# A change to a kernel

A Trainium2 kernel in raw Bass. Each change is traced through the code before it is run; then its result is given, and at the end why.

## The inputs

From the reference program:

~~~python
kernel_name = 'mk_adj_resnorm_d2_adj_512_899bd4'
~~~

The reference program's inputs, by name, type and shape:

~~~text
x: float32 [32, 512, 512]
adj: float32 [512, 512]
L0_gnn_weight: float32 [512, 512]
L0_gnn_bias: float32 [512]
L1_gnn_w_qkv: float32 [512, 1536]
L1_gnn_w_proj: float32 [512, 512]
L1_gnn_b_proj: float32 [512]
L1_gnn_ln_gamma: float32 [512]
L1_gnn_ln_beta: float32 [512]
~~~

## The kernel

This version passes the check below. Parts that the changes do not touch are left out, as marked.

~~~python
from contextlib import ExitStack
import concourse.bass as bass
from concourse import mybir
F32 = mybir.dt.float32
F32R = mybir.dt.float32r
BF16 = mybir.dt.bfloat16
ALU = mybir.AluOpType
ACT = mybir.ActivationFunctionType
P = 128
EPS = 1e-5
MASKED = -1.0e30
def graph_layers(nc, x, adj, w0, b0, wqkv, wproj, bproj, gamma, beta, out):
    B, N, D = x.shape
    T = N // P
    HEAD = 64
    PAIRS = D // (2 * HEAD)
    SCALE = float(HEAD) ** -0.5
    assert N == 512 and D == 512 and T == 4 and PAIRS == 4
# ... lines 19 to 25 left out
    with ExitStack() as whole:
        def keep(name, shape, dt):
            return whole.enter_context(nc.sbuf_tensor(name, shape, dt))
        w_hi = keep("w_hi", [P, 4, T, D], F32R)
        w_lo = keep("w_lo", [P, 4, T, D], F32R)
        mask_bias = keep("mask_bias", [P, T, N], BF16)
# ... lines 32 to 39 left out
        psum = [whole.enter_context(nc.psum_tensor(f"bank{i}", [P, 512], F32)) for i in range(8)]
# ... lines 41 to 45 left out
        with ExitStack() as first:
            def sb(name, shape, dt):
                return first.enter_context(nc.sbuf_tensor(name, shape, dt))
            def sem(name):
                return first.enter_context(nc.semaphore(name))
# ... lines 51 to 86 left out
            with nc.Block() as block:
# ... lines 88 to 105 left out
                def _(pe):
                    pe.wait_ge(ident_made, 2)
                    pe.wait_ge(adj_loaded, 16)
                    for m in range(T):
                        for n in range(T):
                            last = pe.transpose(psum[m][:, n * P:(n + 1) * P], adj_in[:, n, m * P:(m + 1) * P],
                                                ident[:])
                        last.then_inc(adj_turned, 1)
                @block.scalar
                def _(act):
                    for m in range(T):
                        act.wait_ge(adj_turned, m + 1)
                        act.activation(adjt_hi[:, m, :], psum[m][:], ACT.Copy).then_inc(adjt_hi_made, 1)
                @block.vector
                def _(dve):
                    dve.wait_ge(adj_loaded, 16)
                    dve.tensor_scalar(mask_bias[:], adj_in[:], 0.0, MASKED, ALU.is_equal, ALU.mult)
                    for m in range(T):
                        dve.wait_ge(adjt_hi_made, m + 1)
                        dve.tensor_tensor(adjt_lo[:, m, :], psum[m][:], f32(adjt_hi[:, m, :]), ALU.subtract)\
# ... lines 126 to 149 left out
            yz_bank = psum[0:4]
            turn_bank = psum[4:6]
            with nc.Block() as block:
                @block.sync
                def _(sp):
# ... lines 155 to 169 left out
                    def batch(b, first=False, last=False):
                        if not last:
# ... lines 172 to 176 left out
                        if isinstance(b, int) and b < 2:
                            more_w(4 + 8 * b)
                        if last:
# ... lines 180 to 185 left out
                        if isinstance(b, int) and b == 0:
# ... lines 187 to 191 left out
                    batch(B - 1, last=True)
# ... lines 193 to 199 left out
                def _(pool):
# ... lines 201 to 205 left out
                    def add_b0(b, j):
                        pool.wait_ge(xlo_made, b * 4 + (j + 1))
                        if not (isinstance(b, int) and b == 0):
                            pool.wait_ge(res_made, b * 4 + (j - 3))
                        pool.tensor_tensor(xb[:, j, :], x_in[:, j, :], b0_row[:], ALU.add).then_inc(xb_made, 1)
                    def batch(b, first=False, last=False):
                        for j in range(T):
# ... lines 213 to 215 left out
                            if not last:
# ... lines 217 to 226 left out
                    batch(B - 1, last=True)
                @block.tensor
                def _(pe):
                    def y(b, j, first=False):
# ... lines 231 to 234 left out
                        for a, c in ((x_hi, adjt_hi), (x_hi, adjt_lo), (x_lo, adjt_hi)):
                            if j == 0 and c is adjt_hi:
                                pe.wait_ge(xhi_made if a is x_hi else xlo_made, b * 4 + 4)
                            for m in range(T):
                                last = pe.matmul(bank[:], a[:, m, j * P:(j + 1) * P], c[:, m, :],
                                                 start=n == 0, stop=n == 11)
                                n += 1
                        last.then_inc(yz_done, 1)
                    def z(b, j):
                        bank = yz_bank[j]
                        if isinstance(b, int) and b == 0 and j == 0:
                            pe.wait_ge(w0lo_made, T)
                        for m in range(T):
                            if j == 0:
                                pe.wait_ge(ylo_made, b * 4 + (m + 1))
                            for i, (a, c) in enumerate(((yt_hi, w0_hi), (yt_hi, w0_lo), (yt_lo, w0_hi))):
                                last = pe.matmul(bank[:], a[:, m, j * P:(j + 1) * P], c[:, m, :],
                                                 start=m == 0 and i == 0, stop=m == 3 and i == 2)
                        last.then_inc(yz_done, 1)
                    def turn(b, j, free=True):
# ... lines 255 to 257 left out
                        for d in range(T):
                            last = pe.transpose(turn_bank[j % 2][:, d * P:(d + 1) * P], u[:, j, d * P:(d + 1) * P],
                                                ident[:])
                        last.then_inc(u_turned, 1)
# ... lines 262 to 282 left out
                def _(act):
# ... lines 284 to 290 left out
                    def normalise(b, j):
                        act.wait_ge(shift_made, b * 4 + (j + 1))
                        act.activation(u[:, j, :], res[:, j % 2, :], ACT.Identity, bias=shift[:, j:j + 1],
                                       scale=rstd[:, j:j + 1]).then_inc(u_made, 1)
                    def ut_hi_part(b, j):
                        act.wait_ge(u_turned, b * 4 + (j + 1))
                        if not (isinstance(b, int) and b == 0):
# ... lines 298 to 305 left out
                    def w_hi_part(b, g):
                        if isinstance(b, int) and b < 2:
# ... lines 308 to 311 left out
                    def batch(b, first=False, last=False):
# ... lines 313 to 317 left out
                        if not last:
# ... lines 319 to 322 left out
                        normalise(b, 0)
                        w_hi_part(b, 4)
                        normalise(b, 1)
                        ut_hi_part(b, 0)
                        w_hi_part(b, 5)
                        normalise(b, 2)
                        ut_hi_part(b, 1)
                        w_hi_part(b, 6)
                        normalise(b, 3)
# ... lines 332 to 338 left out
                    batch(B - 1, last=True)
# ... lines 340 to 342 left out
                def _(dve):
# ... lines 344 to 380 left out
                    def w_lo_part(b, g):
                        if isinstance(b, int) and b < 2:
# ... lines 383 to 386 left out
                    def batch(b, first=False, last=False):
# ... lines 388 to 392 left out
                        if not last:
# ... lines 394 to 396 left out
                        if not last:
# ... lines 398 to 400 left out
                        if not last:
# ... lines 402 to 407 left out
                        w_lo_part(b, 5)
                        row_stats(b, 3)
                        ut_lo_part(b, 1)
                        row_shift(b, 3)
                        w_lo_part(b, 6)
                        w_lo_part(b, 7)
                    for m in range(T):
                        x_lo_part(0, m)
                    w0_lo_part()
                    batch(0, first=True)
                    batch(1)
                    with dve.Fori(2, B - 1, 1) as b:
                        batch(b)
                    batch(B - 1, last=True)
                    ut_lo_part(B - 1, 2)
                    ut_lo_part(B - 1, 3)
        with ExitStack() as second:
            def sb(name, shape, dt):
                return second.enter_context(nc.sbuf_tensor(name, shape, dt))
            def sem(name):
                return second.enter_context(nc.semaphore(name))
            q_hi = sb("q_hi", [P, PAIRS, N], F32R)
            q_lo = sb("q_lo", [P, PAIRS, N], F32R)
            k_hi = sb("k_hi", [P, PAIRS, N], F32R)
            k_lo = sb("k_lo", [P, PAIRS, N], F32R)
            v = sb("v", [P, T, 2 * PAIRS, 2, HEAD], F32R)
            probs = sb("probs", [P, 2, 2, N], F32)
            pt_hi = sb("pt_hi", [P, 2, T, N], F32R)
            pt_lo = sb("pt_lo", [P, 2, T, N], F32R)
            ot_hi = sb("ot_hi", [P, PAIRS, N], F32R)
            ot_lo = sb("ot_lo", [P, PAIRS, N], F32R)
            ot = sb("ot", [P, N], F32)
            o = sb("o", [P, T, D], F32)
            t = sb("t", [P, D], F32)
            ub = sb("ub_row", [P, D], F32)
            bias_row = sb("bias_row", [P, 4, 2], F32)
            sums = sb("sums", [P, 4, 2], F32)
            inv_sums = sb("inv_sums", [P, 4, 2], F32)
            stats = sb("o_stats", [P, T, 2, 6], F32)
            mean_var = sb("o_mean_var", [P, T, 2, 2], F32)
# ... lines 448 to 454 stand in the diff
            max_found = sem("max_found")
            exp_made = sem("exp_made")
            inv_made = sem("inv_made")
            probs_made = sem("probs_made")
            probs_turned = sem("probs_turned")
            pthi_made = sem("pthi_made")
            ptlo_made = sem("ptlo_made")
            pv_done = sem("pv_done")
            ot_half = sem("ot_half")
            ot_summed = sem("ot_summed")
            othi_made = sem("othi_made")
            otlo_made = sem("otlo_made")
            qk_done = sem("qk_done")
            qkhi_made = sem("qkhi_made")
            qklo_made = sem("qklo_made")
            v_done = sem("v_done")
            vhi_made = sem("vhi_made")
            vlo_made = sem("vlo_made")
            proj_done = sem("proj_done")
            o_made = sem("o_made")
            stats_made = [sem(f"o_stats_made{i}") for i in range(2)]
            mean_made = [sem(f"o_mean_made{i}") for i in range(2)]
            eps_added = [sem(f"o_eps_added{i}") for i in range(2)]
            rstd_made = [sem(f"o_rstd_made{i}") for i in range(2)]
            shift_made = sem("o_shift_made")
            gamma_done = sem("gamma_done")
            o_added = sem("o_added")
            u_loaded = sem("u_loaded")
            last_u_loaded = sem("last_u_loaded")
            u_added = sem("u_added")
# ... lines 485 to 491 stand in the diff
                    return probs[:, n // 2, n % 2, :], f32(xt_lo[:, n, :])
# ... lines 493 to 502 stand in the diff
                @block.sync
                def _(sp):
                    def load_xt(b):
                        sp.wait_ge(v_done, b * 4)
                        load_u_turned(sp, b)
                    def load_ub(b, n, loaded=u_loaded):
                        sp.dma_start(rows_of(b, n)[1], ub_dram[b - 1, n * P:(n + 1) * P, :]).then_inc(loaded, 16)
                    def finish(b, last=False):
                        for n in range(T):
                            sp.wait_ge(y_made, b * 4 + (n - 3))
                            if not last and not (isinstance(b, int) and b == B - 1 and n == T - 1):
                                load_ub(b + (n + 1) // T, (n + 1) % T)
                            sp.dma_start(out[b - 1, n * P:(n + 1) * P, :], o[:, n, :]).then_inc(y_stored, 16)
                    load_ub(1, 0)
                    load_xt(1)
                    with sp.Fori(1, B - 1, 1) as b:
                        load_xt(b + 1)
                        finish(b)
                    sp.wait_ge(v_done, B * 4)
                    for n in range(T):
                        load_ub(B, n, last_u_loaded)
                    finish(B - 1)
                    finish(B, last=True)
                    sp.wait_ge(y_stored, 64 * B)
                @block.gpsimd
                def _(pool):
                    def normalise(b, k):
                        pool.wait_ge(inv_made, b * STEPS + (k + 1))
                        strip, rest = slice(0, STRIP), slice(STRIP, N)
                        pool.tensor_tensor(probs[:, k % 2, 0, strip], probs[:, k % 2, 0, strip],
                                           inv_sums[:, k % 4, 0:1].to_broadcast((P, STRIP)), ALU.mult)
                        for a, cols in ((0, rest), (1, slice(0, N))):
                            pool.tensor_scalar(probs[:, k % 2, a, cols], probs[:, k % 2, a, cols],
                                               inv_sums[:, k % 4, a:a + 1], 0.0, ALU.mult, ALU.add)\
                                .then_inc(probs_made, 1)
                    def power(b, n, i):
                        pool.wait_ge(eps_added[i], b * 4 + (n - 3))
                        pool.tensor_tensor(rstd[:, n, i:i + 1], var_eps[:, n, i:i + 1], half_neg[:], ALU.pow)\
                            .then_inc(rstd_made[i], 1)
                    def add_ub(b, n):
                        if isinstance(b, int) and b == B:
                            pool.wait_ge(last_u_loaded, 64)
                        else:
                            pool.wait_ge(u_loaded, b * 64 + 16 * (n - 3))
                        pool.wait_ge(o_added, b * 4 + (n - 3))
                        t_row, ub_row = rows_of(b, n)
                        pool.tensor_tensor(t_row, t_row, ub_row, ALU.add).then_inc(u_added, 1)
                    def batch(b, last_part=True, more=True):
# ... lines 551 to 563 stand in the diff
                    batch(B - 1, more=False)
                    for i in range(T + 3):
                        if i < T:
                            power(B, i, 0)
                        if 0 <= i - 1 < T:
                            add_ub(B, i - 1)
                        if 0 <= i - 2 < T:
                            power(B, i - 2, 1)
                @block.tensor
                def _(pe):
                    def scores(b, k):
                        pair, n = k // T % PAIRS, k % T
                        if n == 0:
# ... lines 577 to 613 stand in the diff
                            if g == 0:
                                pe.wait_ge(xt_loaded, b * 128 + 128)
                            if g % 12 == 0:
                                if i >= 2:
                                    pe.wait_ge(qklo_made, b * 8 + (i - 1))
                                elif not begin and isinstance(b, int) and b == 1:
                                    pe.wait_ge(vlo_made, 3 + i)
                                elif not begin:
                                    pe.wait_ge(o_made, b * 4 + (i - 5))
                            pair, w = i // 2, i % 2
                            a, c = ((w_hi, xt_hi), (w_hi, xt_lo), (w_lo, xt_hi))[s]
                            last = pe.matmul(g_bank[i % 2][:], a[:, w, m, pair * P:(pair + 1) * P], c[:, m, :],
                                             start=g % 12 == 0, stop=g % 12 == 11)
                            if g % 12 == 11:
                                last.then_inc(qk_done, 1)
                    def v_matmuls(b, first, count):
                        for g in range(first, first + count):
                            n, (m, s) = g // 12, divmod(g % 12, 3)
                            if g % 12 == 0:
                                if n < 2:
                                    pe.wait_ge(qklo_made, b * 8 + (7 + n))
                                else:
                                    pe.wait_ge(vlo_made, b * 4 + (n - 1))
                            a, c = ((xt_hi, w_hi), (xt_hi, w_lo), (xt_lo, w_hi))[s]
                            last = pe.matmul(g_bank[n % 2][:], a[:, m, n * P:(n + 1) * P], c[:, 2, m, :],
                                             start=g % 12 == 0, stop=g % 12 == 11)
                            if g % 12 == 11:
                                last.then_inc(v_done, 1)
                    def project(b, first, count):
                        for g in range(first, first + count):
                            n, (p, s) = g // 12, divmod(g % 12, 3)
                            if g % 12 == 0:
                                if n >= 2:
                                    pe.wait_ge(o_made, b * 4 + (n - 5))
                                elif isinstance(b, int) and b == B:
                                    pe.wait_ge(o_made, 4 * (B - 1) + n - 1)
                                else:
                                    pe.wait_ge(vlo_made, b * 4 + (3 + n))
                            if n == 0 and s == 0 and p >= PAIRS - 2:
                                pe.wait_ge(otlo_made, b * 4 + (p - 3))
                            a, c = ((ot_hi, w_hi), (ot_hi, w_lo), (ot_lo, w_hi))[s]
                            last = pe.matmul(g_bank[n % 2][:], a[:, p, n * P:(n + 1) * P], c[:, 3, p, :],
                                             start=g % 12 == 0, stop=g % 12 == 11)
                            if g % 12 == 11:
# ... lines 658 to 675 stand in the diff
                    batch(0, last_part=False)
                    with pe.Fori(1, B - 1, 1) as b:
                        batch(b)
                    batch(B - 1, more=False)
                    project(B, 0, 48)
                @block.scalar
                def _(act):
                    def exponent(b, k):
                        for a in range(2):
                            act.wait_ge(max_found, b * 32 + (2 * k + a + 1))
                            act.activation(probs[:, k % 2, a, :], probs[:, k % 2, a, :], ACT.Exp,
                                           bias=bias_row[:, k % 4, a:a + 1], scale=-1.0,
                                           accum_out=sums[:, k % 4, a:a + 1]).then_inc(exp_made, 1)
                    def pt_hi_part(b, k):
                        n = k % T
                        for a in range(2):
                            act.wait_ge(probs_turned, b * 32 + (2 * k + a + 1))
                            act.activation(pt_hi[:, a, :, n * P:(n + 1) * P],
                                           t_bank[a][:].rearrange("p (m n) -> p m n", m=T), ACT.Copy)\
                                .then_inc(pthi_made, 1)
                    def qk_hi_part(b, i):
                        act.wait_ge(qk_done, b * 8 + (i + 1))
                        act.activation((q_hi, k_hi)[i % 2][:, i // 2, :], g_bank[i % 2][:], ACT.Copy)\
                            .then_inc(qkhi_made, 1)
                    def v_hi_part(b, n):
                        act.wait_ge(v_done, b * 4 + (n + 1))
                        act.activation(v[:, n, :, 0, :], g_bank[n % 2][:].rearrange("p (h d) -> p h d", d=HEAD),
                                       ACT.Copy).then_inc(vhi_made, 1)
                    def ot_halves(b, p):
                        act.wait_ge(pv_done, b * 8 + (2 * p + 1))
                        if not (isinstance(b, int) and b * PAIRS + p == 0):
                            act.wait_ge(otlo_made, b * 4 + p)
                        act.activation(ot[0:HEAD, :], o_bank[0][HEAD:P, :], ACT.Copy).then_inc(ot_half, 1)
                        act.wait_ge(pv_done, b * 8 + (2 * p + 2))
                        act.activation(ot[HEAD:P, :], o_bank[1][0:HEAD, :], ACT.Copy).then_inc(ot_half, 1)
                    def ot_hi_part(b, p):
                        act.wait_ge(ot_summed, b * 8 + (2 * p + 2))
                        if p == 0 and not (isinstance(b, int) and b == 0):
                            act.wait_ge(proj_done, b * 4)
                        act.activation(ot_hi[:, p, :], ot[:], ACT.Copy).then_inc(othi_made, 1)
                    def result(b, n):
                        act.wait_ge(shift_made, b * 4 + (n - 3))
                        act.activation(o[:, n, :], rows_of(b, n)[0], ACT.Identity, bias=shift[:, n:n + 1],
                                       scale=rstd[:, n, 1:2]).then_inc(y_made, 1)
                    def unit_hi(b, k, i, more):
                        if k // T == 0:
                            v_hi_part(b, i)
                        elif k // T >= 2 and more:
# ... lines 724 to 743 stand in the diff
                    exponent(0, 1)
                    batch(0, last_part=False)
# ... lines 746 to 773 stand in the diff
                        dve.wait_ge(qkhi_made, b * 8 + (i + 1))
                        hi, lo = ((q_hi, q_lo), (k_hi, k_lo))[i % 2]
                        dve.tensor_tensor(lo[:, i // 2, :], g_bank[i % 2][:], f32(hi[:, i // 2, :]), ALU.subtract)\
                            .then_inc(qklo_made, 1)
                    def v_lo_part(b, n):
                        dve.wait_ge(vhi_made, b * 4 + (n + 1))
                        dve.tensor_tensor(v[:, n, :, 1, :], g_bank[n % 2][:].rearrange("p (h d) -> p h d", d=HEAD),
                                          f32(v[:, n, :, 0, :]), ALU.subtract).then_inc(vlo_made, 1)
                    def ot_sum(b, p):
                        for a in range(2):
                            dve.wait_ge(ot_half, b * 8 + (2 * p + a + 1))
                            h = slice(a * HEAD, (a + 1) * HEAD)
                            dve.tensor_tensor(ot[h, :], o_bank[a][h, :], ot[h, :], ALU.add).then_inc(ot_summed, 1)
                    def ot_lo_part(b, p):
                        dve.wait_ge(othi_made, b * 4 + (p + 1))
                        dve.tensor_tensor(ot_lo[:, p, :], ot[:], f32(ot_hi[:, p, :]), ALU.subtract)\
                            .then_inc(otlo_made, 1)
                    def statistics(b, n, i, rows_of):
                        dve.bn_stats(stats[:, n, i, :], rows_of).then_inc(stats_made[i], 1)
                        dve.wait_ge(stats_made[i], 1)
                        dve.wait_ge(stats_made[i], b * 4 + (n - 3))
                        dve.bn_aggr(mean_var[:, n, i, :], stats[:, n, i, :]).then_inc(mean_made[i], 1)
                        dve.wait_ge(mean_made[i], b * 4 + (n - 3))
                        dve.tensor_scalar(var_eps[:, n, i:i + 1], mean_var[:, n, i, 1:2], EPS, None, ALU.add)\
                            .then_inc(eps_added[i], 1)
                    def row_shift(b, n):
                        dve.wait_ge(rstd_made[1], b * 4 + (n - 3))
                        dve.tensor_scalar(shift[:, n:n + 1], mean_var[:, n, 1, 0:1], rstd[:, n, 1:2], -1.0,
                                          ALU.mult, ALU.mult).then_inc(shift_made, 1)
                    def add_bproj(b, n):
                        dve.wait_ge(proj_done, b * 4 + (n - 3))
                        if n == 0 and not (isinstance(b, int) and b == 1):
                            dve.wait_ge(y_stored, b * 64 - 64)
                        dve.tensor_tensor(o[:, n, :], g_bank[n % 2][:], bproj_row[:], ALU.add).then_inc(o_made, 1)
                    def first_statistics(b, n):
                        dve.wait_ge(o_made, b * 4 + (n - 3))
                        statistics(b, n, 0, o[:, n, :])
                    def add_layernorm(b, n):
                        t_row = rows_of(b, n)[0]
                        if not (isinstance(b, int) and (b == B or (b == 1 and n == 0))):
                            dve.wait_ge(y_made, b * 4 + (n - 4))
                        dve.scalar_tensor_tensor(out=t_row, in0=o[:, n, :], scalar=mean_var[:, n, 0, 0:1],
                                                 in1=gamma_row[:], op0=ALU.subtract, op1=ALU.mult)\
                            .then_inc(gamma_done, 1)
                        dve.wait_ge(rstd_made[0], b * 4 + (n - 3))
                        dve.wait_ge(gamma_done, b * 4 + (n - 3))
                        dve.scalar_tensor_tensor(out=t_row, in0=t_row, scalar=rstd[:, n, 0:1], in1=o[:, n, :],
                                                 op0=ALU.mult, op1=ALU.add).then_inc(o_added, 1)
                    def last_statistics(b, n):
                        dve.wait_ge(u_added, b * 4 + (n - 3))
                        statistics(b, n, 1, rows_of(b, n)[0])
                    def unit_lo(b, k, i, more):
                        if k // T == 0:
                            v_lo_part(b, i)
                        elif k // T >= 2 and more:
                            qk_lo_part(b + 1, (k // T - 2) * 4 + i)
# ... lines 830 to 872 stand in the diff
                            add_bproj(B, i)
                            first_statistics(B, i)
                        if 0 <= i - 1 < T:
                            add_layernorm(B, i - 1)
                        if 0 <= i - 2 < T:
                            last_statistics(B, i - 2)
                        if 0 <= i - 3 < T:
                            row_shift(B, i - 3)
_INS = ["x", "adj", "L0_gnn_weight", "L0_gnn_bias", "L1_gnn_w_qkv", "L1_gnn_w_proj", "L1_gnn_b_proj",
        "L1_gnn_ln_gamma", "L1_gnn_ln_beta"]
def kernel(**inputs):
    import numpy as _np
    import concourse.bacc as _bacc
    from concourse import mybir as _mybir
    from concourse.bass_utils import run_bass_kernel_spmd as _run
    nc = _bacc.Bacc("TRN2", target_bir_lowering=False, num_devices=1)
    arrays, args = {}, []
    for name in _INS:
        a = _np.ascontiguousarray(inputs[name])
        arrays[f"in_{name}_dram"] = a
        args.append(nc.dram_tensor(f"in_{name}_dram", a.shape, _mybir.dt.from_np(a.dtype), kind="ExternalInput").ap())
    shape = arrays["in_x_dram"].shape
    out = nc.dram_tensor("out_0_dram", shape, _mybir.dt.float32, kind="ExternalOutput").ap()
    graph_layers(nc, *args, out)
    r = _run(nc, [arrays], core_ids=[0])
    return r.results[0]["out_0_dram"]
~~~

## The check

Each version is built for the chip and then run in the instruction-level simulator with its race detector on. The run must end, and the outputs must be finite and agree with the reference within bounds. A version can fail by a data race, a semaphore race, a deadlock, NaN or inf, wrong values, a read of memory that it has not written, or a refusal by the build. The simulator fills memory that was never written with NaN and refuses most reads of bytes that still belong to an earlier tile.

## Change 1, to the kernel above

~~~diff
--- before.py
+++ after.py
@@ -448,7 +448,8 @@
             var_eps = sb("o_var_eps", [P, T, 2], F32)
             rstd = sb("o_rstd", [P, T, 2], F32)
             shift = sb("o_shift", [P, T], F32)
-            s_bank, t_bank, o_bank, g_bank = psum[0:2], psum[2:4], psum[4:6], psum[6:8]
+            s_bank, t_bank, g_bank = (psum[0:2], psum[2:4]), psum[4:6], psum[6:8]
+            o_bank = t_bank
             STEPS = PAIRS * T
             STRIP = 32
             scores_made = sem("scores_made")
@@ -485,7 +486,10 @@
             y_made = sem("y_made")
             y_stored = sem("y_stored")
             O_STEP = [4, 5, 6, 7]
-            LN_STEP = [7, 9, 11, 13]
+            LN_STEP = [6, 8, 10, 12]
+            FILL = [12, 18, 12, 6]
+            BEFORE = [sum(FILL[:n]) for n in range(T)]
+            assert sum(FILL) == 48
             assert LN_STEP[-1] + 2 < STEPS
             def rows_of(b, n):
                 if isinstance(b, int) and b == B:
@@ -493,10 +497,10 @@
                 return t[:], ub[:]
             def row_at(k, steps):
                 return steps.index(k) if k in steps else None
-            def output_at(b, k, j):
-                if j == 2 and k == 6:
-                    return None
-                if k % T == j or (j == 2 and k == 7):
+            def output_at(b, k):
+                if k == T - 1 + T:
+                    return (b, 0)
+                if k % T == 1 and k != 1 + T:
                     return (b - 1, PAIRS - 1) if k < T else (b, k // T - 1)
                 return None
             with nc.Block() as block:
@@ -551,13 +555,14 @@
                         for k in range(STEPS):
                             if last_part and row_at(k - 2, LN_STEP) is not None:
                                 power(b, row_at(k - 2, LN_STEP), 1)
-                            if k + 1 < STEPS or more:
-                                normalise(b, k + 1)
+                            if k + 2 < STEPS or more:
+                                normalise(b, k + 2)
                             if last_part and row_at(k - 1, LN_STEP) is not None:
                                 add_ub(b, row_at(k - 1, LN_STEP))
                             if last_part and row_at(k, O_STEP) is not None:
                                 power(b, row_at(k, O_STEP), 0)
                     normalise(0, 0)
+                    normalise(0, 1)
                     batch(0, last_part=False)
                     with pool.Fori(1, B - 1, 1) as b:
                         batch(b)
@@ -577,37 +582,40 @@
                             pe.wait_ge(qklo_made, (b + k // STEPS) * 8 + (2 * pair + 2))
                         parts = ((q_hi, k_hi), (q_hi, k_lo), (q_lo, k_hi))
                         for a in range(2):
-                            if not (isinstance(b, int) and b * STEPS + k == 0):
-                                pe.wait_ge(max_found, b * 32 + (2 * k + a - 1))
+                            if not (isinstance(b, int) and b * STEPS + k < 2):
+                                pe.wait_ge(max_found, b * 32 + (2 * k + a - 3))
                         for i, (l, r) in enumerate(parts):
                             for a in range(2):
                                 h = slice(a * HEAD, (a + 1) * HEAD)
-                                last = pe.matmul(s_bank[a][:], l[h, pair, n * P:(n + 1) * P], r[h, pair, :],
+                                last = pe.matmul(s_bank[k % 2][a][:], l[h, pair, n * P:(n + 1) * P], r[h, pair, :],
                                                  start=i == 0, stop=i == 2)
                                 if i == 2:
                                     last.then_inc(scores_made, 1)
                     def turn(b, k):
                         for a in range(2):
                             pe.wait_ge(probs_made, b * 32 + (2 * k + a + 1))
-                            if not (isinstance(b, int) and b * STEPS + k == 0):
+                            if k % T:
                                 pe.wait_ge(ptlo_made, b * 32 + (2 * k + a - 1))
+                            elif not (isinstance(b, int) and b * STEPS + k == 0):
+                                pe.wait_ge(ot_summed, b * 8 + (k // 2 + a - 1))
                             for m in range(T):
                                 last = pe.transpose(t_bank[a][:, m * P:(m + 1) * P],
                                                     probs[:, k % 2, a, m * P:(m + 1) * P], ident[:])
                             last.then_inc(probs_turned, 1)
                     def attend_v(b, p):
-                        for a in range(2):
-                            pe.wait_ge(ptlo_made, b * 32 + (8 * p + 7 + a))
-                            if a == 0:
+                        for keys in ((0, 1, 2), (3,)):
+                            for a in range(2):
+                                if 0 in keys:
+                                    pe.wait_ge(ptlo_made, b * 32 + (8 * p + 7 + a))
                                 if p == 0:
-                                    pe.wait_ge(vlo_made, b * 4 + 4)
-                                if not (isinstance(b, int) and b * PAIRS + p == 0):
-                                    pe.wait_ge(ot_summed, b * 8 + 2 * p)
-                            for m in range(T):
-                                w = v[:, m, 2 * p + a, :, :].rearrange("p s d -> p (s d)")
-                                pe.matmul(o_bank[a][:], w, pt_hi[:, a, m, :], start=m == 0, stop=False)
-                                last = pe.matmul(o_bank[a][:], w, pt_lo[:, a, m, :], start=False, stop=m == T - 1)
-                            last.then_inc(pv_done, 1)
+                                    pe.wait_ge(vlo_made, b * 4 + keys[-1] + 1)
+                                for m in keys:
+                                    w = v[:, m, 2 * p + a, :, :].rearrange("p s d -> p (s d)")
+                                    pe.matmul(o_bank[a][:], w, pt_hi[:, a, m, :], start=m == 0, stop=False)
+                                    last = pe.matmul(o_bank[a][:], w, pt_lo[:, a, m, :], start=False,
+                                                     stop=m == T - 1)
+                                if 3 in keys:
+                                    last.then_inc(pv_done, 1)
                     def qk_matmuls(b, first, count, begin=False):
                         for g in range(first, first + count):
                             i, (m, s) = g // 12, divmod(g % 12, 3)
@@ -658,18 +666,19 @@
                                 last.then_inc(proj_done, 1)
                     def batch(b, last_part=True, more=True):
                         for k in range(STEPS):
+                            group, part = divmod(k, T)
+                            if k % 2 == 0 and (k + 2 < STEPS or more):
+                                scores(b, k + 2)
+                                scores(b, k + 3)
                             turn(b, k)
-                            if k + 2 < STEPS or more:
-                                scores(b, k + 2)
-                            group, part = divmod(k, T)
+                            if group == 0:
+                                v_matmuls(b, BEFORE[part], FILL[part])
+                            elif group == 1 and last_part:
+                                project(b, BEFORE[part], FILL[part])
+                            elif group >= 2 and more:
+                                qk_matmuls(b + 1, 48 * (group - 2) + BEFORE[part], FILL[part])
                             if part == T - 1:
                                 attend_v(b, group)
-                            elif group == 0:
-                                v_matmuls(b, 16 * part, 16)
-                            elif group == 1 and last_part:
-                                project(b, 16 * part, 16)
-                            elif group >= 2 and more:
-                                qk_matmuls(b + 1, 48 * (group - 2) + 16 * part, 16)
                     qk_matmuls(0, 0, 96, begin=True)
                     scores(0, 0)
                     scores(0, 1)
@@ -724,20 +733,16 @@
                             qk_hi_part(b + 1, (k // T - 2) * 4 + i)
                     def batch(b, last_part=True, more=True):
                         for k in range(STEPS):
-                            if k == 3:
-                                unit_hi(b, k, 3, more)
                             pt_hi_part(b, k)
-                            if k % T == 3 and k > 3:
-                                unit_hi(b, k, 3, more)
                             if last_part and row_at(k - 2, LN_STEP) is not None:
                                 result(b, row_at(k - 2, LN_STEP))
-                            for j, stage_of in ((0, ot_halves), (2, ot_hi_part)):
-                                if output_at(b, k, j) and (last_part or k >= T):
-                                    stage_of(*output_at(b, k, j))
                             if k + 2 < STEPS or more:
                                 exponent(b, k + 2)
-                            if k % T < 3:
-                                unit_hi(b, k, k % T, more)
+                            unit_hi(b, k, k % T, more)
+                            if output_at(b, k) and (last_part or k >= T):
+                                ot_hi_part(*output_at(b, k))
+                            if k % T == T - 1:
+                                ot_halves(b, k // T)
                     for i in range(2 * PAIRS):
                         qk_hi_part(0, i)
                     exponent(0, 0)
@@ -746,28 +751,24 @@
                     with act.Fori(1, B - 1, 1) as b:
                         batch(b)
                     batch(B - 1, more=False)
-                    ot_halves(B - 1, PAIRS - 1)
                     ot_hi_part(B - 1, PAIRS - 1)
                     for n in range(T):
                         result(B, n)
                 @block.vector
                 def _(dve):
-                    def masked_max(b, k, waited=False):
-                        if not waited:
-                            dve.wait_ge(scores_made, b * 32 + (2 * k + 2))
+                    def masked_max(b, k):
                         for a in range(2):
-                            dve.tensor_tensor_reduce(probs[:, k % 2, a, :], s_bank[a][:], mask_bias[:, k % T, :],
+                            dve.wait_ge(scores_made, b * 32 + (2 * k + a + 1))
+                            dve.tensor_tensor_reduce(probs[:, k % 2, a, :], s_bank[k % 2][a][:], mask_bias[:, k % T, :],
                                                      -SCALE, 3.0e38, ALU.add, ALU.min,
                                                      bias_row[:, k % 4, a:a + 1]).then_inc(max_found, 1)
                     def inverse(b, k):
                         dve.wait_ge(exp_made, b * 32 + (2 * k + 2))
                         dve.reciprocal(inv_sums[:, k % 4, :], sums[:, k % 4, :]).then_inc(inv_made, 1)
-                    def pt_lo_part(b, k, scores_too):
+                    def pt_lo_part(b, k):
                         cols = slice(k % T * P, (k % T + 1) * P)
                         for a in range(2):
                             dve.wait_ge(pthi_made, b * 32 + (2 * k + a + 1))
-                            if a == 1 and scores_too:
-                                dve.wait_ge(scores_made, b * 32 + (2 * k + 6))
                             dve.tensor_tensor(pt_lo[:, a, :, cols], t_bank[a][:].rearrange("p (m n) -> p m n", m=T),
                                               f32(pt_hi[:, a, :, cols]), ALU.subtract).then_inc(ptlo_made, 1)
                     def qk_lo_part(b, i):
@@ -830,43 +831,39 @@
                     def batch(b, last_part=True, more=True):
                         for k in range(STEPS):
                             ahead = k + 2 < STEPS or more
-                            if k + 1 < STEPS or more:
-                                inverse(b, k + 1)
-                            if k % T in (1, 2):
+                            if k % T:
                                 unit_lo(b, k, k % T - 1, more)
-                            elif k == 3:
-                                unit_lo(b, k, 3, more)
-                            if last_part and k == O_STEP[3]:
-                                add_bproj(b, 3)
-                            pt_lo_part(b, k, ahead)
+                            pt_lo_part(b, k)
                             if last_part and row_at(k - 2, LN_STEP) is not None:
                                 row_shift(b, row_at(k - 2, LN_STEP))
                             if ahead:
-                                masked_max(b, k + 2, waited=True)
-                            for j, stage_of in ((1, ot_sum), (2, ot_lo_part)):
-                                if output_at(b, k, j) and (last_part or k >= T):
-                                    stage_of(*output_at(b, k, j))
-                            if last_part and row_at(k, O_STEP) is not None:
-                                if k != O_STEP[3]:
-                                    add_bproj(b, row_at(k, O_STEP))
-                                first_statistics(b, row_at(k, O_STEP))
+                                masked_max(b, k + 2)
                             if last_part and row_at(k - 1, LN_STEP) is not None:
                                 last_statistics(b, row_at(k - 1, LN_STEP))
+                            if last_part and row_at(k, O_STEP) is not None:
+                                add_bproj(b, row_at(k, O_STEP))
+                                first_statistics(b, row_at(k, O_STEP))
                             if last_part and row_at(k, LN_STEP) is not None:
                                 add_layernorm(b, row_at(k, LN_STEP))
-                            if k % T == 2 or (k % T == 3 and k > 3):
-                                unit_lo(b, k, k % T, more)
+                            if k % T == T - 1:
+                                unit_lo(b, k, T - 1, more)
+                            if ahead:
+                                inverse(b, k + 2)
+                            if output_at(b, k) and (last_part or k >= T):
+                                ot_lo_part(*output_at(b, k))
+                            if k % T == T - 1:
+                                ot_sum(b, k // T)
                     for i in range(2 * PAIRS):
                         qk_lo_part(0, i)
                     masked_max(0, 0)
                     masked_max(0, 1)
                     inverse(0, 0)
+                    inverse(0, 1)
                     batch(0, last_part=False)
                     batch(1)
                     with dve.Fori(2, B - 1, 1) as b:
                         batch(b)
                     batch(B - 1, more=False)
-                    ot_sum(B - 1, PAIRS - 1)
                     ot_lo_part(B - 1, PAIRS - 1)
                     for i in range(T + 3):
                         if i < T:
~~~

### Trace

1. Hunks in diff order.
- Banks: `s_bank` becomes two pairs, psum 0-1 and 2-3; `t_bank` is psum 4-5; `g_bank` stays 6-7; `o_bank` aliases `t_bank`.
- Tables: `LN_STEP` becomes [6, 8, 10, 12]; `FILL`, `BEFORE` are new; `output_at` loses `j`.
- Pool: `normalise(b, k + 2)` instead of k+1, plus a `normalise(0, 1)` prologue.
- PE: `scores` waits on `max_found` two steps back; `turn` waits on `ot_summed` when k % 4 == 0; `attend_v` is split by keys; scores are issued in pairs at even k; fills are 12, 18, 12, 6.
- ACT: order becomes `pt_hi_part`, `result`, `exponent`, `unit_hi`, `ot_hi_part`, `ot_halves`.
- DVE: `masked_max` waits per half; `pt_lo_part` loses a wait; `inverse(b, k + 1)` at the top of the step becomes `inverse(b, k + 2)` near its end; `last_statistics` comes before `add_bproj`.

2. Score banks. Can PE overwrite scores still being read? `scores(b, k)` waits for `max_found` at `b * 32 + (2 * k + a - 3)`. For b=0, k=2, a=0 that is 1, the reduce of step 0 half 0, on the same bank `s_bank[0][0]`. For k=3, a=1 it is 4, step 1 half 1. The skip `b * STEPS + k < 2` covers only the first use of each pair. At even k, `scores(k + 3)` needs `masked_max(k + 1)`, issued in DVE step k-1, whose inputs PE supplied by step k-1. No cycle here.

3. Shared `t_bank`/`o_bank`. `attend_v(p)` first writes bank a after `ptlo_made` reaches 8p+7+a, the last read of the turned strip for step 4p+3. Turn 4 then waits `ot_summed` at 8b+1 for bank 0 and 8b+2 for bank 1. `ot_sum` half 0 follows `ot_half` 1, so both reads of bank 0 are over by then; half 1 likewise. The two accumulations interleave in different banks, so the rule in the Trainium skill's PSUM page that one `first_mm` clears its own bank's bits does no harm.

4. Fills. `BEFORE` is [0, 12, 30, 42], so groups 0, 1, 2, 3 end at g=11, 23, 35, 47, in parts 0, 1, 2, 3. Group n=2 starts at g=24 in part 1 and for v waits `vlo_made` 4b+1. `v_lo_part(0)` is at the top of DVE step 1, before `pt_lo_part(1)`, with its ACT half in step 0: satisfiable. For `project`, g=24 at k=5 waits `o_made` 4b-3, produced by `add_bproj(b, 0)` in DVE step 4. g=36 at k=6 needs `add_bproj(b, 1)` from step 5. Both are satisfiable.

5. Output staging. `output_at` gives (b-1, 3) at k=1, (b, 0) at k=7, (b, 1) at 9, (b, 2) at 13. At k=7 ACT runs `ot_hi_part(b, 0)` and then `ot_halves(b, 1)`, which waits `otlo_made` 4b+1; DVE runs `ot_lo_part(b, 0)` before `ot_sum(b, 1)`. `proj_done` 4b comes from part 3, before `attend_v(1)`. The order is consistent.

6. Softmax pipeline in batch 0. Prologue inverses are 0 and 1; DVE step k then issues `inverse(k + 2)`. Pool step k waits `inv_made` at `b * STEPS + (k + 3)`, exactly that inverse. With `last_part=False` the Pool step holds only `normalise`. PE `turn(k)` needs `normalise(k)`, from Pool step k-2. The buffer `probs[:, k % 2]` is rewritten by `masked_max(k + 2)` only after `pt_lo_part(k)` has waited through `pthi_made` and hence `probs_turned`. Batch 0 runs on.

7. Layer norm in batch 1, the first with `last_part`. Does `inverse(b, k + 2)` behind `last_statistics` interact with Pool's order? Pool step k, in program order: `power(…, 1)` for LN row k-2, `normalise(b, k + 2)`, `add_ub` for LN row k-1, `power(…, 0)` for O row k.
DVE step k: `pt_lo_part`, `row_shift`, `masked_max(k + 2)`, `last_statistics` for LN row k-1, `add_bproj`, `first_statistics`, `add_layernorm`, `inverse(b, k + 2)`.

8. Steps 4 to 6 by hand, b=1. k=4: DVE gives `add_bproj(1, 0)`, its statistics and then `inverse(1, 6)`; Pool normalises 6, then `power(1, 0, 0)`. k=5 is alike for row 1. k=6: DVE reaches `add_layernorm(1, 0)`, which waits `rstd_made[0]` >= 1, supplied by Pool step 4. It then increments `o_added` to 1, and `inverse(1, 8)` raises `inv_made` to 25 (inverses 0 to 24 counted over both batches). Pool finishes `normalise(1, 8)`.

9. Step 7, b=1. Row 0 has LN_STEP 6, so k-1 matches.
- DVE runs `last_statistics(1, 0)`, whose first line is `dve.wait_ge(u_added, b * 4 + (n - 3))`, that is u_added >= 1.
- The only increment of `u_added` is in `add_ub`. `add_ub(1, 0)` is in Pool step 7, after `normalise(1, 9)`.
- `normalise(1, 9)` begins with `pool.wait_ge(inv_made, b * STEPS + (k + 1))` = 16 + 10 = 26.
- The 26th increment is `inverse(1, 9)`, at the end of DVE step 7, behind the blocked `last_statistics(1, 0)`.
DVE waits for Pool and Pool for DVE. Both queues execute in order: the Trainium skill's PSUM page calls the VectorE and GpSimdE queues strict FIFO, so nothing slips past.

10. Could another count save it? `u_added` starts the block with no earlier `add_ub`, since batch 0 has no last part. `inv_made` stands at 25: two from the prologue, sixteen from batch 0, seven from steps 0 to 6 of batch 1. In the old text `inverse(b, k + 1)` led the DVE step, so `normalise(b, k + 1)` could always go ahead of `add_ub`; `normalise(b, k + 2)` in the same place needs an inverse that stands behind `last_statistics`. The final tail after the loops is never reached.

11. Remaining places. `power(…, 1)` stands before `normalise` and so is not part of the cycle. Operands such as `s_bank[k % 2][a][:]` are one PSUM input and one SBUF input, legal for VectorE.

12. Weighing. Bank sharing and fills close in steps 2 to 5, and batch 0 shows no race. The circular wait of step 9 holds on every schedule, at step 7 of batch 1, so the forecast is that the run stalls there with DVE on `u_added` and Pool on `inv_made`.

Verdict before the run: it deadlocks (chance of passing: 2 in 100).

### Result

The version deadlocked.

~~~text
DeadlockException: Deadlock detected!
simulate(): machine quiescent with 18 timeline(s) still parked — deadlock:
  Core 0: PL waits for DVE, DVE waits for PL.
  The program has branches, so an instruction said to be still to come may never run.
  Core 0: PL is stuck at I-1583 (TensorTensor, kernel.py:536): inv_made (Sem143) is 25 and must be >= 26. DVE I-4824 (Rec
~~~

## Trying a fix

Step 9 found this: `inv_made` at 25, needing 26, is Pool inside `normalise(1, 9)`, and the DVE side of the message is `last_statistics(1, 0)` on `u_added`. The message is cut at the DVE instruction. The repair puts `add_ub` ahead of `normalise` in Pool's step.

~~~diff
--- before.py
+++ after.py
@@ -556,8 +556,8 @@
                             if last_part and row_at(k - 2, LN_STEP) is not None:
                                 power(b, row_at(k - 2, LN_STEP), 1)
+                            if last_part and row_at(k - 1, LN_STEP) is not None:
+                                add_ub(b, row_at(k - 1, LN_STEP))
                             if k + 2 < STEPS or more:
                                 normalise(b, k + 2)
-                            if last_part and row_at(k - 1, LN_STEP) is not None:
-                                add_ub(b, row_at(k - 1, LN_STEP))
                             if last_part and row_at(k, O_STEP) is not None:
                                 power(b, row_at(k, O_STEP), 0)
~~~

In Pool step 7 `add_ub(1, 0)` now needs only `o_added` from DVE step 6 and a loaded row, so `last_statistics(1, 0)` proceeds and `inverse(1, 9)` releases `normalise(1, 9)`. The same holds at steps 9, 11 and 13. No count or buffer changes. The remaining risk is a race or stall that the early deadlock hid, in the shared banks or the tail; recounting their waits shows none. Chance of passing: 88 in 100.

The patched version passed the check.

The pass bears out step 9's circle and, in the simulator, the bank sharing and the tail beyond it; the patched version was not run on a chip. The patch cures the fault, keeping the late `inverse`; `normalise` loses its place ahead of `add_ub`. By the code, moving `inverse` before `last_statistics` would also break the circle (not run). One correction: "DVE I-4824 (Rec" fits the reciprocal in `inverse`; that DVE stands in `last_statistics` follows from the code.

## Why change 1 failed

The code decides the case: two in-order queues stall for good when each waits for an increment that stands later on the other.

In the first kernel `inverse(b, k + 1)` led the DVE step, so `normalise(b, k + 1)` could finish before `add_ub` was due.

A chip would hang too (not run): the Trainium skill's PSUM page calls the VectorE and GpSimdE queues strict FIFO.

The trace in hindsight. Step 9 decided it, with step 7's two program orders and step 8's count; those steps hold. The stuck TensorTensor fits the strip multiply that opens `normalise`.

Of the trace's other steps, the first result settles only that the run gets past batch 0 and stops in batch 1. The patched version touches no PE, ACT or DVE line and passed, so the bank sharing of step 3, the fills of step 4 and the tail also went through the check. Step 9 rests on no left-out line. The trace named no second fault, and none showed.

To carry over. When a producing instruction is moved on one in-order queue, or its consumer is moved earlier on another, list the waits the producer stands behind, and check whether an increment that those waits need comes, directly or through a third queue, only after the instruction that consumes the producer's result.
